# A change to a kernel

A Trainium2 kernel in Tile for eight cores. Each change is traced through the code before it is run; then its result is given, and at the end why.

## The inputs

From the reference program:

~~~python
kernel_name = 'mk_flamingo_gated_d1_seqx_r4_f8da83'
~~~

The reference program's inputs, by name, type and shape, before any split over the cores:

~~~text
x: bfloat16 [64, 128, 256]
ctx_1024: bfloat16 [64, 128, 256]
g_xattn: bfloat16 [1]
g_ffn: bfloat16 [1]
L0_ffn_w_router: bfloat16 [256, 16]
L0_ffn_b_router: bfloat16 [16]
L0_ffn_w1: bfloat16 [1024, 256]
L0_ffn_b1: bfloat16 [1024]
L0_ffn_w2: bfloat16 [256, 1024]
L0_ffn_b2: bfloat16 [256]
~~~

## The kernel

This version passes the check below.

~~~python
import numpy as np
from concourse import bass, mybir
from concourse.libnrt import get_dma_mask_from_physical, logical_to_physical_core_id, PhysicalAddress
BF = mybir.dt.bfloat16
F32 = mybir.dt.float32
ALU = mybir.AluOpType
AF = mybir.ActivationFunctionType
ENG = mybir.EngineType
NB, S, D, H, NH, NE = 8, 128, 256, 1024, 16, 16
NC = 8
BIG = -1.0e30
LIM = 300.0
def input_shard_spec():
    sh = (("core_a", "core_b", "hbm"), None, None)
    return {"x": sh, "ctx_1024": sh}
def _consts(nc):
    import ml_dtypes
    ident = np.eye(128, dtype=np.float32)
    p = np.arange(128)
    par = np.stack([(p // 16) % 2 == 0, (p // 16) % 2 == 1], axis=1).astype(np.float32)
    ind = np.zeros((16, H), np.float32)
    for e in range(NE):
        ind[e, 64 * e:64 * (e + 1)] = 1.0
    return (
        nc.inline_tensor(ident.astype(ml_dtypes.bfloat16), "ident_c"),
        nc.inline_tensor(par, "par_c"),
        nc.inline_tensor(ind.astype(ml_dtypes.bfloat16), "ind_c"),
    )
def kernel(tc, ins, outs):
    nc = tc.nc
    out = outs[0]
    x_d, c_d = ins["x"], ins["ctx_1024"]
    ident_d, par_d, ind_d = _consts(nc)
    with (
        tc.sbuf_pool(name="const", bufs=1) as cp,
        tc.sbuf_pool(name="work", bufs=3) as wp,
        tc.sbuf_pool(name="pt", bufs=3) as ptp,
        tc.psum_pool(name="ps", bufs=2) as sp,
        tc.psum_pool(name="pm", bufs=1) as mp,
    ):
        ident = cp.tile([128, 128], BF, name="ident")
        par = cp.tile([128, 2], F32, name="par")
        ind = cp.tile([128, H], BF, name="ind")
        mks = [cp.tile([128, 128], BF, name=f"mk{i}") for i in range(3)]
        xt = [cp.tile([128, 2, D], BF, name=f"x{i}") for i in range(4)]
        vt = [cp.tile([128, 2, D + 16], BF, name=f"v{i}") for i in range(4)]
        w1n = cp.tile([128, 8, D], BF, name="w1n")
        w2n = cp.tile([128, 2, H], BF, name="w2n")
        wr = cp.tile([128, 2, NE], BF, name="wr")
        br = cp.tile([128, NE], BF, name="br")
        b2 = cp.tile([128, D], BF, name="b2")
        g = cp.tile([128, 2], BF, name="g")
        xv = x_d[:, :, :].rearrange("b s d -> s b d")
        cv = c_d[:, :, :].rearrange("b s d -> s b d")
        w1v = ins["L0_ffn_w1"][:, :].rearrange("(c p) d -> p c d", p=128)
        nc.scalar.dma_start(out=w1n[:, 0:4, :], in_=w1v[:, 0:4, :])
        nc.scalar.preload_act_table_set("natural_log_exp_and_others")
        nc.sync.dma_start(out=xt[0][:, 0, :], in_=xv[:, 0, :])
        nc.sync.dma_start(out=ident[:], in_=ident_d[:, :])
        nc.sync.dma_start(out=vt[0][:, 0, 0:D], in_=cv[:, 0, :])
        nc.sync.dma_start(out=xt[0][:, 1, :], in_=xv[:, 1, :])
        nc.sync.dma_start(out=par[:], in_=par_d[:, :])
        nc.sync.dma_start(out=w1n[:, 4:8, :], in_=w1v[:, 4:8, :])
        nc.sync.dma_start(out=vt[0][:, 1, 0:D], in_=cv[:, 1, :])
        nc.sync.dma_start(out=xt[1][:], in_=xv[:, 2:4, :])
        nc.sync.dma_start(out=w2n[:], in_=ins["L0_ffn_w2"][:, :].rearrange("(c p) h -> p c h", p=128))
        nc.gpsimd.memset(ind[:], 0.0)
        for i in range(4):
            nc.gpsimd.memset(vt[i][:, :, D:D + 16], 1.0)
        nc.gpsimd.dma_start(out=g[:, 0:1], in_=ins["g_xattn"][:].unsqueeze(0).to_broadcast([128, 1]))
        nc.gpsimd.dma_start(out=g[:, 1:2], in_=ins["g_ffn"][:].unsqueeze(0).to_broadcast([128, 1]))
        nc.gpsimd.dma_start(out=wr[:], in_=ins["L0_ffn_w_router"][:, :].rearrange("(c p) e -> p c e", p=128))
        nc.gpsimd.dma_start(out=b2[:], in_=ins["L0_ffn_b2"][:].unsqueeze(0).to_broadcast([128, D]))
        nc.sync.dma_start(out=vt[1][:, :, 0:D], in_=cv[:, 2:4, :])
        nc.sync.dma_start(out=xt[2][:], in_=xv[:, 4:6, :])
        nc.sync.dma_start(out=ind[1:17, :], in_=ind_d[:, :])
        nc.sync.dma_start(out=ind[0:1, :], in_=ins["L0_ffn_b1"][:].unsqueeze(0))
        nc.sync.dma_start(out=br[:], in_=ins["L0_ffn_b_router"][:].unsqueeze(0).to_broadcast([128, NE]))
        nc.sync.dma_start(out=vt[2][:, :, 0:D], in_=cv[:, 4:6, :])
        nc.sync.dma_start(out=xt[3][:], in_=xv[:, 6:8, :])
        nc.sync.dma_start(out=vt[3][:, :, 0:D], in_=cv[:, 6:8, :])
        tg = cp.tile([128, 2], F32, name="tg")
        eps = cp.tile([128, 1], F32, name="eps")
        ones = cp.tile([128, 128], BF, name="ones")
        wrf = cp.tile([128, 2, NE], F32, name="wrf")
        wrh = cp.tile([128, 2, 2, NE], BF, name="wrh")
        w1T = cp.tile([128, 2, H], BF, name="w1T")
        w2T = cp.tile([128, 8, D], BF, name="w2T")
        recv = cp.tile([128, NC, NB, D], BF, name="recv")
        yo = [cp.tile([128, 2, D], BF, name=f"yo{i}") for i in range(4)]
        mv1 = [cp.tile([128, 2, 2], F32, name=f"mv1_{i}") for i in range(4)]
        nm1 = [cp.tile([128, 2], F32, name=f"nm1_{i}") for i in range(4)]
        rs1 = [cp.tile([128, 2], F32, name=f"rs1_{i}") for i in range(4)]
        xh = [cp.tile([128, D], BF, name=f"xh{b}") for b in range(NB)]
        bank = {"o": "a", "tx": "a", "lp": "a", "mT": "c", "hp0": "b", "tq": "d", "hp1": "c", "y": "d"}
        def mtile(name, tag=None):
            return mp.tile([128, 512], F32, name=name, tag=tag or bank[name])
        def mtile_bf(name, tag=None):
            return mp.tile([128, 1024], BF, name=name, tag=tag or bank[name])
        def X(b):
            return xt[b // 2][:, b % 2, :]
        def V(b):
            return vt[b // 2][:, b % 2, :]
        st = {}
        def ln1_stats_v(i, js=(0, 1)):
            for j in js:
                s6 = wp.tile([128, 6], F32, name="s6")
                nc.vector.bn_stats(s6[:], xt[i][:, j, :])
                yield
                nc.vector.bn_aggr(mv1[i][:, j, :], s6[:])
                yield
            w = slice(js[0], js[-1] + 1)
            nc.vector.tensor_scalar(nm1[i][:, w], mv1[i][:, w, 0], -1.0, None, ALU.mult)
            yield
        def ln1_stats_a(i, js=(0, 1)):
            w = slice(js[0], js[-1] + 1)
            nc.scalar.activation(rs1[i][:, w], mv1[i][:, w, 1], AF.Ln, bias=eps[:])
            nc.scalar.activation(rs1[i][:, w], rs1[i][:, w], AF.Exp, scale=-0.5)
        def ln1_stats(i, js=(0, 1)):
            for _ in ln1_stats_v(i, js):
                pass
            ln1_stats_a(i, js)
        def mvn(v):
            if ("mvn", v) not in st:
                st["mvn", v] = wp.tile([128, 2, 2], F32, name="mvn")
            return st["mvn", v]
        def ln1_next(b):
            s6 = wp.tile([128, 6], F32, name="s6")
            nc.vector.bn_stats(s6[:], X(b))
            yield
            mv = mvn(b - 4)
            nc.vector.bn_aggr(mv[:, 1, :], s6[:])
            yield
            nm = wp.tile([128, 1], F32, name="nmn")
            nc.vector.tensor_scalar(nm[:], mv[:, 1, 0:1], -1.0, None, ALU.mult)
            st["nm", b] = nm
            yield
        def ln1_apply(b, eng):
            i, j = b // 2, b % 2
            if b >= 4:
                eng.tensor_scalar(xh[b][:], X(b), st.pop(("nm", b))[:], st.pop(("rs", b))[:], ALU.add, ALU.mult)
                return
            eng.tensor_scalar(xh[b][:], X(b), nm1[i][:, j:j + 1], rs1[i][:, j:j + 1], ALU.add, ALU.mult)
        def warm(n):
            p = mtile("o")
            for _ in range(n):
                nc.tensor.matmul(p[:], lhsT=ones[:], rhs=ones[:, 0:1].to_broadcast([128, 512]), start=True, stop=True)
        def T_pe(b):
            p = mtile_bf("tq")
            for c in range(2):
                nc.tensor.transpose(p[:, 128 * c:128 * c + 128], xh[b][:, 128 * c:128 * c + 128], ident[:])
            for c in range(2):
                nc.tensor.transpose(p[:, 256 + 128 * c:384 + 128 * c], V(b)[:, 128 * c:128 * c + 128], ident[:])
            st["tq", b] = p
        def T_ev(b):
            p = st.pop(("tq", b))
            kT = wp.tile([128, 2, 128], BF, name="kT")
            qT = wp.tile([128, 2, 2, 128], BF, name="qT")
            pq = p[:, 0:256].rearrange("p (c q) -> p c q", c=2)
            nc.vector.tensor_scalar(qT[:, :, 0, :], pq, par[:, 0:1], None, ALU.mult)
            yield
            nc.vector.tensor_scalar(qT[:, :, 1, :], pq, par[:, 1:2], None, ALU.mult)
            yield
            nc.vector.tensor_copy(kT[:], p[:, 256:512].rearrange("p (c q) -> p c q", c=2))
            st["qk", b] = (qT, kT)
            yield
        def S_pe(b, ts=(0, 1)):
            qT, kT = st["qk", b]
            for t in ts:
                st["s", b, t] = sp.tile([128, 8, 128], F32, name="s")
            for c in range(2):
                for t in ts:
                    for g2 in range(2):
                        r = 32 * (2 * t + g2)
                        nc.tensor.matmul(
                            st["s", b, t][:, 4 * g2 + 2 * c:4 * g2 + 2 * c + 2, :],
                            lhsT=kT[r:r + 32, c, :], rhs=qT[r:r + 32, c, :, :],
                            start=True, stop=True, tile_position=(r, 0))
            if 1 in ts:
                del st["qk", b]
        def S_exp(b, t):
            P = ptp.tile([128, 8, 128], BF, name=f"P{t}")
            nc.scalar.activation(P[:], st.pop(("s", b, t))[:], AF.Exp, scale=0.25)
            st["P", b, t] = P
        def S_mask(b, t):
            P = st["P", b, t]
            nc.gpsimd.affine_select(out=P[:], in_=P[:], pattern=[[0, 8], [1, 128]], compare_op=ALU.is_ge,
                                    fill=0.0, base=0, channel_multiplier=-1)
        def PV_pe(b, t):
            if t == 0:
                st["o", b] = mtile("o")
            o = st["o", b]
            P = st.pop(("P", b, t))
            for i in range(8):
                g2, c, eo = (i >> 2) & 1, (i >> 1) & 1, i & 1
                h = 8 * c + 2 * (2 * t + g2) + eo
                rhs = V(b)[:, 16 * h:D + 16].rearrange("p (n d) -> p n d", d=16)[:, ::(16 - h), :]
                nc.tensor.matmul(o[:, 32 * h:32 * h + 32], lhsT=P[:, i, :], rhs=rhs, start=True, stop=True)
        def PV_ev(b):
            o = st.pop(("o", b))
            ov = o[:].rearrange("p (h n d) -> p h n d", h=16, n=2)
            a = wp.tile([128, D], BF, name="a")
            rd = wp.tile([128, 16, 1], F32, name="rd")
            nc.vector.reciprocal(rd[:], ov[:, :, 1, 0:1])
            yield
            nc.vector.scalar_tensor_tensor(a[:].rearrange("p (h d) -> p h d", h=16), ov[:, :, 0, :], tg[:, 0:1],
                                           rd[:].to_broadcast([128, 16, 16]), ALU.mult, ALU.mult)
            yield
            x1 = wp.tile([128, D], BF, name="x1")
            nc.vector.tensor_tensor(x1[:], a[:], X(b), ALU.add)
            st["x1", b] = [x1]
            yield
            s6 = wp.tile([128, 6], F32, name="s6f")
            mv = mvn(b)
            nc.vector.bn_stats(s6[:], x1[:])
            st["x1", b] += [mv]
            yield
            nc.vector.bn_aggr(mv[:, 0, :], s6[:])
            yield
            x1b = wp.tile([128, D], BF, name="x1b")
            nc.vector.tensor_tensor(x1b[:], x1[:], b2[:], ALU.add)
            st["x1b", b] = x1b
            yield
        def PV_rs(b):
            mv = st["x1", b][1]
            n = 2 if b + 4 < NB and ("nm", b + 4) in st else 1
            lnv = wp.tile([128, 2], F32, name="lnv")
            rr = wp.tile([128, 2], F32, name="rr")
            r2g = wp.tile([128, 1], F32, name="r2g")
            mk = mks[b % 3]
            nc.scalar.activation(lnv[:, 0:n], mv[:, 0:n, 1], AF.Ln, bias=eps[:])
            nc.scalar.activation(rr[:, 0:n], lnv[:, 0:n], AF.Exp, scale=-0.5)
            r2 = rr[:, 0:1]
            if n == 2:
                st["rs", b + 4] = rr[:, 1:2]
            st["x1", b] += [r2, mk, r2g]
            yield
            nc.scalar.activation(mk[:, 0:1], lnv[:, 0:1], AF.Exp, scale=0.5)
            nc.scalar.activation(mk[:, 32:33], mv[:, 0, 0:1], AF.Copy)
            nc.scalar.activation(r2g[:], rr[:, 0:1], AF.Copy, scale=tg[:, 1:2])
            yield
        def X_pe(b):
            x1 = st["x1", b][0]
            p = mtile_bf("tx")
            for c in range(2):
                nc.tensor.transpose(p[:, 128 * c:128 * c + 128], x1[:, 128 * c:128 * c + 128], ident[:])
            st["tx", b] = p
        def X_ev(b):
            xT = wp.tile([128, 2, 128], BF, name="xT")
            nc.vector.tensor_copy(xT[:], st.pop(("tx", b))[:, 0:256].rearrange("p (c q) -> p c q", c=2))
            st["xT", b] = xT
        def R_pe(b):
            xT = st["xT", b]
            lp = mtile("lp", "d" if b == 0 else None)
            for c in range(2):
                for l in range(2):
                    nc.tensor.matmul(lp[:, 0:16], lhsT=xT[:, c, :], rhs=wrh[:, l, c, :], start=(c + l == 0),
                                     stop=(c + l == 2))
            st["lp", b] = lp
        def R_ev(b):
            _, _, r2, mk, _ = st["x1", b]
            lg = wp.tile([128, 16], F32, name="lg")
            nc.vector.scalar_tensor_tensor(lg[:], st.pop(("lp", b))[:, 0:16], r2, br[:], ALU.mult, ALU.add)
            yield
            m8 = wp.tile([128, 8], F32, name="m8")
            nc.vector.max(m8[:], lg[:])
            yield
            nc.vector.tensor_scalar(mk[:, 1:17], lg[:], m8[:, 3:4], BIG, ALU.is_lt, ALU.mult)
            yield
        def M_pe(b):
            p = mtile_bf("mT", "d" if b == 0 else None)
            nc.tensor.transpose(p[:, 0:128], st["x1", b][3][:], ident[:])
            st["mT", b] = p
        def M_ev(b):
            mT = wp.tile([128, 128], BF, name="mTs")
            nc.vector.tensor_copy(mT[:], st.pop(("mT", b))[:, 0:128])
            st["mTs", b] = mT
        def F1_pe(b, half, jjs=(0, 1, 2, 3)):
            xT, mT = st["xT", b], st["mTs", b]
            if jjs[0] == 0:
                st["hp", b, half] = mtile(f"hp{half}")
            hp = st["hp", b, half]
            for jj in jjs:
                j = 4 * half + jj
                for c in range(2):
                    nc.tensor.matmul(hp[:, 128 * jj:128 * jj + 128], lhsT=w1T[:, c, 128 * j:128 * j + 128],
                                     rhs=xT[:, c, :], start=(c == 0), stop=False)
                nc.tensor.matmul(hp[:, 128 * jj:128 * jj + 128], lhsT=ind[:, 128 * j:128 * j + 128], rhs=mT[:],
                                 start=False, stop=True)
        def F1_ev(b, half):
            hT = wp.tile([128, 4, 128], BF, name=f"hT{half}")
            nc.scalar.activation(hT[:], st.pop(("hp", b, half))[:].rearrange("p (j q) -> p j q", j=4), AF.Relu)
            st["hT", b, half] = hT
        def F2_pe(b, half):
            if half == 0:
                st["y", b] = mtile("y")
            hT = st.pop(("hT", b, half))
            for jj in range(4):
                j = 4 * half + jj
                nc.tensor.matmul(st["y", b][:, 0:256], lhsT=hT[:, jj, :], rhs=w2T[:, j, :], start=(j == 0), stop=(j == 7))
        def F2_ev(b, dst=None):
            dst = yo[b // 2][:, b % 2, :] if dst is None else dst
            _, _, _, _, r2g = st.pop(("x1", b))
            nc.vector.scalar_tensor_tensor(dst, st.pop(("y", b))[:, 0:256], r2g[:], st.pop(("x1b", b))[:], ALU.mult, ALU.add)
        def W1(k):
            p = mtile_bf("tw", "cb"[k])
            st[f"w1{k}"] = p
            for c in range(2):
                for j in range(4):
                    nc.tensor.transpose(p[:, 512 * c + 128 * j:512 * c + 128 * j + 128],
                                        w1n[:, 4 * k + j, 128 * c:128 * c + 128], ident[:])
            yield
            nc.vector.tensor_copy(w1T[:, :, 512 * k:512 * k + 512], p[:].rearrange("p (c h) -> p c h", c=2))
            yield
        def W2(j2):
            p = mtile_bf("tw", "cb"[j2])
            st[f"w2{j2}"] = p
            for jj in range(4):
                j = 4 * j2 + jj
                for c in range(2):
                    nc.tensor.transpose(p[:, 256 * jj + 128 * c:256 * jj + 128 * c + 128],
                                        w2n[:, c, 128 * j:128 * j + 128], ident[:])
            yield
            dst, src = w2T[:, 4 * j2:4 * j2 + 4, :], p[:].rearrange("p (j d) -> p j d", j=4)
            nc.scalar.copy(dst, src)
            yield
        def WS(k):
            p = mtile("ws", "cb"[k])
            for c in range(2):
                nc.tensor.matmul(p[:], lhsT=ones[:], rhs=w1T[:, c, 512 * k:512 * k + 512], start=(c == 0),
                                 stop=(c == 1))
            yield
            nc.scalar.activation(ind[32:33, 512 * k:512 * k + 512], p[32:33, :], AF.Copy, scale=-256.0)
            yield
        def WR():
            p = mtile("wc", "d")
            for c in range(2):
                nc.tensor.matmul(p[:, 0:16], lhsT=ones[:], rhs=wr[:, c, :], start=(c == 0), stop=(c == 1))
            yield
            for c in range(2):
                nc.vector.tensor_tensor(wrf[:, c, :], wr[:, c, :], p[:, 0:16], ALU.subtract)
            yield
            nc.vector.tensor_copy(wrh[:, 0, :, :], wrf[:])
            yield
            nc.vector.tensor_tensor(wrh[:, 1, :, :], wrf[:], wrh[:, 0, :, :], ALU.subtract)
            yield
        def gates():
            nc.vector.tensor_scalar(tg[:], tg[:], 1.0, None, ALU.add)
            yield
            nc.vector.reciprocal(tg[:], tg[:])
            yield
            nc.vector.tensor_scalar(tg[:], tg[:], -2.0, 1.0, ALU.mult, ALU.add)
            yield
        def S_safe(b, t):
            qT, kT = st["qk", b]
            s = sp.tile([128, 8, 128], F32, name="s")
            for g2 in range(2):
                r = 32 * (2 * t + g2)
                for c in range(2):
                    for eo in range(2):
                        nc.tensor.matmul(s[:, 4 * g2 + 2 * c + eo, :], lhsT=qT[r:r + 32, c, eo, :],
                                         rhs=kT[r:r + 32, c, :], start=True, stop=True, tile_position=(r, 0))
            sc = ptp.tile([128, 8, 128], F32, name="sc")
            nc.vector.tensor_copy(sc[:], s[:])
            nc.gpsimd.affine_select(out=sc[:], in_=sc[:], pattern=[[0, 8], [-1, 128]], compare_op=ALU.is_ge,
                                    fill=-3.0e38, base=0, channel_multiplier=1)
            nm = wp.tile([128, 8], F32, name="nmx")
            nc.vector.tensor_reduce(nm[:], sc[:], mybir.AxisListType.X, ALU.max)
            nc.vector.tensor_scalar(nm[:], nm[:], -0.25, None, ALU.mult)
            Q = ptp.tile([128, 8, 128], BF, name="Q")
            for i in range(8):
                nc.scalar.activation(Q[:, i, :], sc[:, i, :], AF.Exp, bias=nm[:, i:i + 1], scale=0.25)
            p = mtile_bf("qt", "d")
            for i in range(8):
                nc.tensor.transpose(p[:, 128 * i:128 * i + 128], Q[:, i, :], ident[:])
            P = ptp.tile([128, 8, 128], BF, name=f"P{t}")
            nc.vector.tensor_copy(P[:], p[:].rearrange("p (i q) -> p i q", i=8))
            st["P", b, t] = P
        def fallback():
            st.clear()
            for b in range(NB):
                T_pe(b)
                for _ in T_ev(b):
                    pass
                for t in range(2):
                    S_safe(b, t)
                del st["qk", b]
                PV_pe(b, 0)
                PV_pe(b, 1)
                for _ in PV_ev(b):
                    pass
                X_pe(b)
                X_ev(b)
                for _ in PV_rs(b):
                    pass
                R_pe(b)
                for _ in R_ev(b):
                    pass
                M_pe(b)
                M_ev(b)
                for h in range(2):
                    F1_pe(b, h)
                    F1_ev(b, h)
                for h in range(2):
                    F2_pe(b, h)
                F2_ev(b, yall[:, b, :])
            with tc.collective(replica_groups=[list(range(8))], shared_outs=[recv[:]], sems=1) as c2:
                c2.remote_dma_broadcast_einops(recv[:].rearrange("p r b d -> p r (b d)"),
                                               yall[:].rearrange("p b d -> p (b d)"), remote_sem=c2.sems[0],
                                               repeat="R p f -> S p R f")
                c2.wait_inc(c2.sems[0], 16, acquire=[recv[:]])
            for r in range(NC):
                nc.sync.dma_start(out=ovw[:, r, :, :], in_=recv[:, r, :, :])
        ovw = out[:, :, :].rearrange("(r b) s d -> s r b d", r=NC)
        phys = [logical_to_physical_core_id(n) for n in range(128)]
        pieces = [(0, 2, 0, D), (2, 4, 0, D), (4, 6, 0, D), (6, 7, 0, D), (7, 8, 0, D // 2), (7, 8, D // 2, D)]
        def send(k):
            b0, b1, d0, d1 = pieces[k]
            src = yo[b0 // 2][:, b0 % 2:b0 % 2 + b1 - b0, d0:d1]
            for arm in tc.SwitchCoreId([ENG.Pool, ENG.SP], n=128):
                r = arm.logical % 8
                root = phys[arm.logical - r]
                if r:
                    pa = PhysicalAddress.from_phys(root)
                    cc.remote_dma(recv[:, r, b0:b1, d0:d1], src, remote_sem=cc.sems[k], pid=pa.pnc,
                                  routing_id=pa.rid, dma_engine_mask=get_dma_mask_from_physical(int(arm), root))
                else:
                    if k == 0:
                        cc.wait_entry_barrier(synchronizes=[])
                    nc.sync.dma_start(out=ovw[:, 0, b0:b1, d0:d1], in_=src)
                    inc = sum(bin(get_dma_mask_from_physical(phys[arm.logical + q], root)).count("1")
                              for q in range(1, 8))
                    cc.wait_inc(cc.sems[k], inc, acquire=[recv[:, 1:8, b0:b1, d0:d1]])
                    for b in range(b0, b1):
                        nc.sync.dma_start(out=ovw[:, 1:8, b, d0:d1], in_=recv[:, 1:8, b, d0:d1])
        ctr = cp.tile([128, 2, D], BF, name="ctr")
        flag = cp.tile([128, 32], BF, name="flag")
        flags = cp.tile([128, NC, 32], BF, name="flags")
        yall = cp.tile([128, NB, D], BF, name="yall")
        fi = cp.tile([1, 1], mybir.dt.int32, name="fi")
        def guard_sq(i):
            src = vt[i][:, :, 0:D]
            st["sq", i] = cp.tile([128, 2, D], BF, name=f"sq{i}")
            nc.gpsimd.tensor_tensor(st["sq", i][:], src, src, ALU.mult)
        def guard_max(i):
            nc.vector.tensor_tensor(ctr[:], st["sq", i][:], st["sq", 0][:] if i == 1 else ctr[:], ALU.max)
        def guard_flag():
            m = wp.tile([128, D], BF, name="gm")
            h = wp.tile([128, NH], F32, name="gh")
            hm = wp.tile([128, 1], F32, name="ghm")
            nc.vector.tensor_tensor(m[:], ctr[:, 0, :], ctr[:, 1, :], ALU.max)
            yield
            nc.vector.tensor_reduce(h[:], m[:].rearrange("p (h d) -> p h d", h=NH), mybir.AxisListType.X, ALU.add)
            nc.vector.tensor_reduce(hm[:], h[:], mybir.AxisListType.X, ALU.max)
            nc.vector.tensor_scalar(flag[:], hm[:].to_broadcast([128, 32]), LIM, None, ALU.is_gt)
        def guard_send():
            cc.remote_dma_broadcast_einops(flags[:], flag[:], remote_sem=cc.sems[len(pieces)], repeat="R p f -> S p R f")
        def guard_any():
            cc.wait_inc(cc.sems[len(pieces)], 16, acquire=[flags[:]])
            p = mtile("fl", "b")
            nc.tensor.matmul(p[0:1, 0:256], lhsT=ones[:, 0:1], rhs=flags[:].rearrange("p r f -> p (r f)"), start=True, stop=True)
            fs = wp.tile([1, 1], F32, name="fs")
            nc.vector.tensor_reduce(fs[:], p[0:1, 0:256], mybir.AxisListType.X, ALU.add)
            nc.vector.tensor_scalar(fi[:], fs[:], 0.0, None, ALU.is_gt)
        with tc.collective(replica_groups=[list(range(8))], shared_outs=[recv[:], flags[:]], sems=len(pieces) + 1) as cc:
            with tc.manual_schedule(engines={ENG.PE, ENG.Activation, ENG.DVE, ENG.Pool}):
                nc.vector.memset(eps[:], 1e-5)
                for m in mks:
                    nc.gpsimd.memset(m[:], 0.0)
                nc.vector.memset(ones[:], 1.0 / 256)
                def go(g, n=9):
                    for _ in range(n):
                        if next(g, 1):
                            break
                w10, w11, w20, w21, ws0, ws1, wc = W1(0), W1(1), W2(0), W2(1), WS(0), WS(1), WR()
                warm(6)
                ln1_stats(0, (0,))
                ln1_apply(0, nc.vector)
                T_pe(0)
                go(w10, 1)
                ln1_stats_v0 = ln1_stats_v(0, (1,))
                go(ln1_stats_v0)
                go(T_ev(0))
                ln1_stats_a(0, (1,))
                nc.scalar.copy(w1T[:, :, 0:512], st["w10"][:].rearrange("p (c h) -> p c h", c=2))
                nc.scalar.activation(tg[:], g[:], AF.Exp, scale=2.0)
                ln1_apply(1, nc.vector)
                S_pe(0)
                S_exp(0, 0)
                S_mask(0, 0)
                T_pe(1)
                go(ws0, 1)
                go(w11, 1)
                ga = gates()
                ls = ln1_stats_v(1)
                for _ in range(3):
                    go(ls, 1)
                    go(ga, 1)
                go(ls)
                go(T_ev(1))
                ln1_stats_a(1)
                S_exp(0, 1)
                S_mask(0, 1)
                S_pe(1, (0,))
                S_exp(1, 0)
                S_mask(1, 0)
                ln1_apply(2, nc.vector)
                ln1_apply(3, nc.vector)
                T_pe(2)
                S_pe(1, (1,))
                S_exp(1, 1)
                S_mask(1, 1)
                go(w11, 1)
                go(ws1, 1)
                go(T_ev(2))
                ln = ln1_next(4)
                go(ln, 1)
                go(ws0, 1)
                go(ws1, 1)
                PV_pe(0, 0)
                PV_pe(0, 1)
                go(wc, 1)
                pv = PV_ev(0)
                go(pv, 1)
                go(ln, 1)
                go(pv, 1)
                go(wc, 1)
                go(pv, 1)
                go(ln)
                go(pv, 1)
                go(wc, 1)
                go(pv, 1)
                S_pe(2, (0,))
                S_exp(2, 0)
                S_mask(2, 0)
                S_pe(2, (1,))
                go(w20, 1)
                X_pe(0)
                X_ev(0)
                go(wc)
                rs = PV_rs(0)
                go(rs)
                S_exp(2, 1)
                ln1_apply(4, nc.gpsimd)
                S_mask(2, 1)
                nc.gpsimd.tensor_scalar(b2[:], b2[:], tg[:, 1:2], None, ALU.mult)
                T_pe(3)
                go(w21, 1)
                PV_pe(1, 0)
                PV_pe(1, 1)
                go(T_ev(3))
                R_pe(0)
                re = R_ev(0)
                pw = PV_ev(1)
                go(pw, 4)
                go(re, 1)
                go(pw, 1)
                go(re)
                S_pe(3)
                X_pe(1)
                M_pe(0)
                go(ln1_next(5))
                M_ev(0)
                X_ev(1)
                nc.vector.tensor_copy(w2T[:, 4:8, :], st["w21"][:].rearrange("p (j d) -> p j d", j=4))
                go(w20, 1)
                rs = PV_rs(1)
                go(rs, 1)
                S_exp(3, 0)
                S_mask(3, 0)
                guard_sq(0)
                T_pe(4)
                F1_pe(0, 0)
                go(rs)
                F1_ev(0, 0)
                R_pe(1)
                re = R_ev(1)
                go(T_ev(4))
                go(re, 1)
                go(pv)
                go(re)
                go(pw)
                F1_pe(0, 1)
                go(ln1_next(6))
                gf = guard_flag()
                def last():
                    b = NB - 1
                    hp = st.pop(("hp", b, 1))
                    h0 = st.pop(("hT", b, 0))
                    h1 = wp.tile([128, 4, 128], BF, name="hT1")
                    hv = hp[:].rearrange("p (j q) -> p j q", j=4)
                    nc.vector.tensor_scalar(h1[:, 0:2, :], hv[:, 0:2, :], 0.0, None, ALU.max)
                    nc.scalar.activation(h1[:, 2:4, :], hv[:, 2:4, :], AF.Relu)
                    r2g = st.pop(("x1", b))[4]
                    x1b = st.pop(("x1b", b))
                    for k in range(2):
                        d = slice(128 * k, 128 * k + 128)
                        y = mtile("y", "da"[k])
                        for j in range(8):
                            nc.tensor.matmul(y[:, 0:128], lhsT=(h0 if j < 4 else h1)[:, j % 4, :], rhs=w2T[:, j, d],
                                             start=(j == 0), stop=(j == 7))
                        nc.vector.scalar_tensor_tensor(yo[3][:, 1, d], y[:, 0:128], r2g[:], x1b[:, d], ALU.mult, ALU.add)
                        send(4 + k)
                def step(v):
                    hv, hs, ht = v < NB, v + 2 < NB, v + 3 < NB
                    h1, h2 = v - 1 < NB, v >= 2
                    pv = te = re = rs = iter(())
                    if v == NB - 1:
                        pv = st.pop("pv7")
                    elif hv:
                        PV_pe(v, 0)
                        PV_pe(v, 1)
                        pv = PV_ev(v)
                    if h2:
                        F1_ev(v - 2, 1)
                    if v + 3 < NB:
                        ln1_apply(v + 3, nc.gpsimd)
                    if v < NB - 1:
                        go(pv, 2)
                    if h2:
                        F2_pe(v - 2, 0)
                    if h1:
                        M_pe(v - 1)
                        M_ev(v - 1)
                    if v < NB - 1:
                        go(pv, 1)
                    if 2 < v + 1 < NB:
                        S_exp(v + 1, 1)
                        S_mask(v + 1, 1)
                    if h2:
                        F2_pe(v - 2, 1)
                    if hs:
                        S_pe(v + 2)
                    if hv:
                        X_pe(v)
                    if v == NB - 1:
                        X_ev(v)
                    if h2:
                        F2_ev(v - 2)
                        if v - 2 in (1, 3, 5):
                            send((v - 2) // 2)
                        if v - 2 == 6:
                            send(3)
                    if hv:
                        go(pv, 1)
                        if v != NB - 1:
                            X_ev(v)
                        go(pv, 1)
                    if ht:
                        T_pe(v + 3)
                        te = T_ev(v + 3)
                    if hs:
                        S_exp(v + 2, 0)
                        S_mask(v + 2, 0)
                    if v <= 4:
                        guard_sq(v - 1)
                    if hv and v < NB - 1:
                        rs = PV_rs(v)
                        go(rs, 1)
                    if h1:
                        F1_pe(v - 1, 0)
                        F1_ev(v - 1, 0)
                    if v == NB - 1:
                        rs = PV_rs(v)
                        go(rs, 1)
                    go(rs)
                    go(te)
                    if v == NB - 3:
                        guard_max(3)
                        go(gf, 1)
                    if v == NB - 2:
                        go(gf)
                        guard_send()
                    if hv:
                        R_pe(v)
                        re = R_ev(v)
                    go(re, 1)
                    go(pv)
                    go(re)
                    if h1:
                        F1_pe(v - 1, 1)
                    if v == NB - 2:
                        PV_pe(v + 1, 0)
                        PV_pe(v + 1, 1)
                        st["pv7"] = PV_ev(v + 1)
                        go(st["pv7"], 3)
                    if v <= 2:
                        go(ln1_next(v + 5))
                    if 3 <= v <= 4:
                        guard_max(v - 2)
                for v in range(2, NB + 1):
                    step(v)
                last()
                guard_any()
        unsafe = nc.values_load(fi[0:1, 0:1], min_val=0, max_val=1)
        with tc.If(unsafe > 0):
            fallback()
~~~

## The check

Each version is built for the chip and then run in the instruction-level simulator with its race detector on. The run must end, and the outputs must be finite and agree with the reference within bounds. A version can fail by a data race, a semaphore race, a deadlock, NaN or inf, wrong values, a read of memory that it has not written, or a refusal by the build. The simulator fills memory that was never written with NaN and refuses most reads of bytes that still belong to an earlier tile. Tile gives a tile its slot at its first write; tiles of one tag take their slots in the order in which the code first writes them, while other ready work may be reordered; a deadlock over slots is found when the kernel is built.

## Change 1, to the kernel above

~~~diff
--- before.py
+++ after.py
@@ -120,25 +120,21 @@
             for _ in ln1_stats_v(i, js):
                 pass
             ln1_stats_a(i, js)
-        def mvn(v):
-            if ("mvn", v) not in st:
-                st["mvn", v] = wp.tile([128, 2, 2], F32, name="mvn")
-            return st["mvn", v]
         def ln1_next(b):
             s6 = wp.tile([128, 6], F32, name="s6")
             nc.vector.bn_stats(s6[:], X(b))
             yield
-            mv = mvn(b - 4)
-            nc.vector.bn_aggr(mv[:, 1, :], s6[:])
-            yield
-            nm = wp.tile([128, 1], F32, name="nmn")
-            nc.vector.tensor_scalar(nm[:], mv[:, 1, 0:1], -1.0, None, ALU.mult)
-            st["nm", b] = nm
+            mv = wp.tile([128, 2], F32, name="mvx")
+            nc.vector.bn_aggr(mv[:], s6[:])
+            st["mvx", b] = mv
             yield
         def ln1_apply(b, eng):
             i, j = b // 2, b % 2
             if b >= 4:
-                eng.tensor_scalar(xh[b][:], X(b), st.pop(("nm", b))[:], st.pop(("rs", b))[:], ALU.add, ALU.mult)
+                mv = st.pop(("mvx", b))
+                rs = wp.tile([128, 1], F32, name="rsx")
+                nc.gpsimd.tensor_scalar(rs[:], mv[:, 1:2], 1e-5, -0.5, ALU.add, ALU.pow)
+                eng.tensor_scalar(xh[b][:], X(b), mv[:, 0:1], rs[:], ALU.subtract, ALU.mult)
                 return
             eng.tensor_scalar(xh[b][:], X(b), nm1[i][:, j:j + 1], rs1[i][:, j:j + 1], ALU.add, ALU.mult)
         def warm(n):
@@ -211,11 +207,11 @@
             st["x1", b] = [x1]
             yield
             s6 = wp.tile([128, 6], F32, name="s6f")
-            mv = mvn(b)
+            mv = wp.tile([128, 2], F32, name="mvf")
             nc.vector.bn_stats(s6[:], x1[:])
             st["x1", b] += [mv]
             yield
-            nc.vector.bn_aggr(mv[:, 0, :], s6[:])
+            nc.vector.bn_aggr(mv[:], s6[:])
             yield
             x1b = wp.tile([128, D], BF, name="x1b")
             nc.vector.tensor_tensor(x1b[:], x1[:], b2[:], ALU.add)
@@ -223,20 +219,17 @@
             yield
         def PV_rs(b):
             mv = st["x1", b][1]
-            n = 2 if b + 4 < NB and ("nm", b + 4) in st else 1
-            lnv = wp.tile([128, 2], F32, name="lnv")
-            rr = wp.tile([128, 2], F32, name="rr")
+            lnv = wp.tile([128, 1], F32, name="lnv")
+            rr = wp.tile([128, 1], F32, name="rr")
             r2g = wp.tile([128, 1], F32, name="r2g")
             mk = mks[b % 3]
-            nc.scalar.activation(lnv[:, 0:n], mv[:, 0:n, 1], AF.Ln, bias=eps[:])
-            nc.scalar.activation(rr[:, 0:n], lnv[:, 0:n], AF.Exp, scale=-0.5)
+            nc.scalar.activation(lnv[:], mv[:, 1:2], AF.Ln, bias=eps[:])
+            nc.scalar.activation(rr[:], lnv[:], AF.Exp, scale=-0.5)
             r2 = rr[:, 0:1]
-            if n == 2:
-                st["rs", b + 4] = rr[:, 1:2]
             st["x1", b] += [r2, mk, r2g]
             yield
-            nc.scalar.activation(mk[:, 0:1], lnv[:, 0:1], AF.Exp, scale=0.5)
-            nc.scalar.activation(mk[:, 32:33], mv[:, 0, 0:1], AF.Copy)
+            nc.scalar.activation(mk[:, 0:1], lnv[:], AF.Exp, scale=0.5)
+            nc.scalar.activation(mk[:, 32:33], mv[:, 0:1], AF.Copy)
             nc.scalar.activation(r2g[:], rr[:, 0:1], AF.Copy, scale=tg[:, 1:2])
             yield
         def X_pe(b):
@@ -487,18 +480,15 @@
                 ln1_apply(1, nc.vector)
                 S_pe(0)
                 S_exp(0, 0)
-                S_mask(0, 0)
                 T_pe(1)
                 go(ws0, 1)
                 go(w11, 1)
                 ga = gates()
                 ls = ln1_stats_v(1)
-                for _ in range(3):
-                    go(ls, 1)
-                    go(ga, 1)
                 go(ls)
+                nc.gpsimd.tensor_scalar(rs1[1][:], mv1[1][:, :, 1], 1e-5, -0.5, ALU.add, ALU.pow)
                 go(T_ev(1))
-                ln1_stats_a(1)
+                S_mask(0, 0)
                 S_exp(0, 1)
                 S_mask(0, 1)
                 S_pe(1, (0,))
@@ -506,6 +496,7 @@
                 S_mask(1, 0)
                 ln1_apply(2, nc.vector)
                 ln1_apply(3, nc.vector)
+                go(ga)
                 T_pe(2)
                 S_pe(1, (1,))
                 S_exp(1, 1)
@@ -559,16 +550,16 @@
                 S_pe(3)
                 X_pe(1)
                 M_pe(0)
+                X_ev(1)
+                M_ev(0)
+                go(w20, 1)
+                nc.scalar.copy(w2T[:, 4:8, :], st["w21"][:].rearrange("p (j d) -> p j d", j=4))
+                S_exp(3, 0)
+                S_mask(3, 0)
                 go(ln1_next(5))
-                M_ev(0)
-                X_ev(1)
-                nc.vector.tensor_copy(w2T[:, 4:8, :], st["w21"][:].rearrange("p (j d) -> p j d", j=4))
-                go(w20, 1)
+                guard_sq(0)
                 rs = PV_rs(1)
                 go(rs, 1)
-                S_exp(3, 0)
-                S_mask(3, 0)
-                guard_sq(0)
                 T_pe(4)
                 F1_pe(0, 0)
                 go(rs)
~~~

### Trace

1. The diff by hunk.
   - `mvn` goes. `ln1_next` writes a new `mvx` tile [128, 2] and has two yields where it had three. `ln1_apply` for b >= 4 adds a Pool `ALU.pow` into a new tag `rsx`, then applies subtract and mult.
   - `PV_ev` puts mean and variance in a new tag `mvf` [128, 2].
   - `PV_rs` narrows `lnv` and `rr` to [128, 1] and drops the `n == 2` branch and the `("rs", b + 4)` key.
   - Prologue: `S_mask(0, 0)` moves later, `gates()` runs whole after `ln1_apply(3)`, and a Pool pow into `rs1[1]` replaces `ln1_stats_a(1)`.
   - Around b=1: `X_ev(1)` now precedes `M_ev(0)`, the `w21` copy moves from DVE to ACT, and `S_exp(3, 0)`, `S_mask(3, 0)`, `ln1_next(5)` and `guard_sq(0)` change place.

2. Generator counts for `ln1_next`. Is `st["mvx", b]` set before each `ln1_apply(b)`? For b=4, the first `go(ln, 1)` runs bn_stats; the second runs `nc.vector.bn_aggr(mv[:], s6[:])` and sets the key; `go(ln)` then finds the generator exhausted and `next(g, 1)` returns 1. `ln1_apply(4, nc.gpsimd)` comes later. For b=5, `go(ln1_next(5))` precedes step(2), which applies v+3 = 5. For b=6, `go(ln1_next(6))` precedes the step loop, and step(3) applies it. For b=7, step(2) runs `ln1_next(v+5)`, and step(4) applies it. Every pop finds its key.

3. Remaining names. Does any line still use `("nm", …)`, `("rs", …)` or `mvn`? The readers were `ln1_apply`, `PV_rs` and `PV_ev`, all rewritten. The local `rs = PV_rs(0)` in the prologue is a separate variable from the `rs` inside `ln1_apply`. Nothing dangles.

4. Arithmetic. Before: (x + (-mean)) * exp(-0.5 ln(var + eps)). Now `mv[:, 0:1]` is subtracted and the result multiplied by (var + 1e-5) ** -0.5. bn_aggr leaves mean in column 0 and variance in column 1, as `mv1[i][:, w, 0]` and `mv1[i][:, w, 1]` use them. The scalar is the second operand of subtract, so the result is x - mean. The base of the pow is at least about 1e-5, so no NaN arises there. The values agree.

5. Operand rules for the new Pool work. All operands are SBUF, F32 or BF, so the rule that GpSimd cannot touch PSUM is not involved. The two pointer scalars `mv[:, 0:1]` and `rs[:]` are both F32. `mv1[1][:, :, 1]` is [128, 2] with a step of two F32 elements, matching `rs1[1][:]`. Whether the Pool tensor_scalar takes `ALU.pow` the Trainium skill does not say; nothing printed forbids it. A small build risk stays with that operator.

6. The Pool write of `rs` followed at once by its read. The Trainium skill's GPSIMD page warns that consecutive Pool instructions are no barrier between Q7 cores when one reads partitions another core wrote. Here both instructions cover partitions 0 to 127 and each partition reads its own value, so core k consumes what core k wrote. Tile also tracks the RAW dependency on the tile `rsx`. The pair is ordered.

7. Slots of the new tags, three each in `wp`. `mvx` is written for 4, 5, 6, 7; the write for 7 in step(2) needs the slot of 4, whose last reader is the Pool apply of b=4 in the prologue. `rsx` is written for 4..7, and 7 needs 4, read by the Pool instruction directly after it. `mvf` for b needs b-3's readers, the ACT work in `PV_rs(b-3)`. For b=3, `PV_ev(3)` runs in step(3), after `PV_rs(0)` in the prologue. `rr` for b=3 needs `R_ev(0)`, also in the prologue. No wait points forward.

8. Prologue queue order. Pool: mask memsets, pow into `rs1[1]`, `S_mask(0,0)`, `S_mask(0,1)`. The pow waits for DVE `go(ls)`, five yields, all run, with `mv1[1]` written for j=0 and 1. DVE before that waits only on `ln1_stats_a(0, (1,))`, T_pe(0) and loads. DVE `ln1_apply(2)` waits on the pow, which depends on earlier DVE work only. `S_mask(0,0)` is needed first by `PV_pe(0, 0)`, much later. No cycle forms.

9. Is `tg` read before its gates now? `go(ga)` runs its three DVE operations after `ln1_apply(3)`. First readers: `PV_ev(0)` with `tg[:, 0:1]`, then `PV_rs(0)` and the Pool multiply of `b2`, all later in code order. ACT writes the initial `tg` before `S_exp(0, 0)`. The move is harmless.

10. The b=1 hunk, PSUM banks. PE order is S_pe(3), X_pe(1), M_pe(0), T_pe(4), F1_pe(0,0).
    - The two `s` slots for b=3 need `S_exp(2,0)` and `S_exp(2,1)`, both earlier on ACT.
    - X_pe(1) on tag a needs `o` of b=1 released, done by the second step of `go(pw, 4)`.
    - M_pe(0) on tag d needs `lp` of b=0 read by the first `go(re, 1)`, also earlier.
    - T_pe(4) on tag d needs `M_ev(0)`; DVE runs `X_ev(1)` then `M_ev(0)`, matching PE's order. It also needs `xh[4]`, whose inputs no longer come from ACT.
    - F1_pe(0,0) on tag b needs the `w21` tile released, now by ACT's copy.

11. ACT in that stretch: w20 copy, w21 copy, `S_exp(3,0)`, the first half of `PV_rs(1)`, the rest, `F1_ev(0,0)`. Both copies read banks filled by earlier PE transposes. `S_exp(3,0)` needs S_pe(3), placed before, and a fourth `P0` slot, released by `PV_pe(0,0)`. `PV_rs(1)` needs bn_aggr of b=1, reached by `go(pw, 4)` plus `go(pw, 1)`. ACT waits on nothing behind itself. The copy keeps BF PSUM input and SBUF output, like `W2`'s own ACT copy; ScalarE may read PSUM at any dtype.

12. `PV_rs` consumers. `st["x1", b]` still grows to [x1, mv, r2, mk, r2g], so `R_ev`'s five-way unpack and `last()`'s index 4 hold. `mk` columns 0 and 32 still get std and mean. In `fallback`, after `st.clear()`, `PV_ev` and `PV_rs` allocate their own `mvf`, `lnv` and `rr`, and no key from `ln1_next` is needed.

13. Guard path. `guard_sq(0)` runs on Pool after `S_mask(3,0)`; `guard_max(1)` in step(3) reads `sq` 0 and 1, and step(2) supplies 1. Semaphores and sends are untouched.

14. Weighing: no step found a fault. The riskiest new access is the Pool pair around `rsx`, closed by Tile's dependency and by equal partitions; the pow operator itself leaves a little doubt about a refusal. The forecast is that the version passes.

Verdict before the run: it passes the check (chance of passing: 88 in 100).

### Result

The version was refused by the build.

~~~text
AssertionError: tensor_scalar on nc.gpsimd: op0=add and op1=pow must each be one of bypass, add, subtract, mult, max, min, is_equal, is_gt, is_ge, is_le, is_lt, the Pool engine's TENSOR_SCALAR op set (neuron-cc: NCC_IXCG966 "Instruction engine check failed (Pool)"; a bit-vector op pair is a Vector-engine-only form there, NCC_IBIR766). not_equal and the bit-vector ops run on nc.vector.tensor_scalar; divide, pow, mod and abs_max on neither engine's tensor_scalar
~~~

## Trying a fix

The build refuses `tensor_scalar` on `nc.gpsimd` with op0=add and op1=pow: add is in the Pool set, pow is not, and the message says that pow is on neither engine's tensor_scalar. Step 5 of the trace left this open as a small build risk. Two added lines carry the pair: the one that writes `rs1[1][:]`, which the builder reaches first, and the one in `ln1_apply` for b >= 4. Mending one alone would leave the other, and moving them to `nc.vector` would not help. A repair has to supply (var + 1e-5) ** -0.5 from allowed operations. ScalarE's Ln with `eps` as bias, then Exp with scale -0.5, does so, as `ln1_stats_a` already does. Done in place, it keeps x's variance separate from `PV_rs`.

~~~diff
--- before.py
+++ after.py
@@ -134,5 +134,6 @@
                 mv = st.pop(("mvx", b))
                 rs = wp.tile([128, 1], F32, name="rsx")
-                nc.gpsimd.tensor_scalar(rs[:], mv[:, 1:2], 1e-5, -0.5, ALU.add, ALU.pow)
+                nc.scalar.activation(rs[:], mv[:, 1:2], AF.Ln, bias=eps[:])
+                nc.scalar.activation(rs[:], rs[:], AF.Exp, scale=-0.5)
                 eng.tensor_scalar(xh[b][:], X(b), mv[:, 0:1], rs[:], ALU.subtract, ALU.mult)
                 return
@@ -487,5 +488,5 @@
                 ls = ln1_stats_v(1)
                 go(ls)
-                nc.gpsimd.tensor_scalar(rs1[1][:], mv1[1][:, :, 1], 1e-5, -0.5, ALU.add, ALU.pow)
+                ln1_stats_a(1)
                 go(T_ev(1))
                 S_mask(0, 0)
~~~

No pow remains, and the Pool apply keeps subtract and mult, both in the printed set. The new ACT work reads `mvx` values that DVE writes earlier in code order, so the fixed queues gain no forward wait. `rsx` is written for 4 to 7 in three slots, and the Pool apply of 4 that frees the first comes in the prologue. The remaining risk is a fault in the reordered hunks that the refusal hid; their bank order traced clean. Chance of passing: 92 in 100.

The patched version passed the check.

The run confirms that without the two pow lines the build accepts the kernel and the check passes; the patched version was not run on a chip. The patch cures the fault for the check. It gives up the move of these powers to Pool: `ln1_stats_a(1)` is back, and each `ln1_apply` for b >= 4 adds two ScalarE activations. The reordered hunks passed only together, so none is proven alone.

## Why change 1 failed

The deciding rule comes from the build's message: both operators of a Pool `tensor_scalar` must be in that engine's set for the instruction. Before the change these lines were safe because the root was formed on ScalarE with `AF.Ln` and `AF.Exp`, and Pool's `tensor_scalar` calls used only add and mult.

On a chip. The build refuses this version, so no program exists and nothing reaches a chip.

The trace in hindsight. Step 5 went wrong. It checked memory spaces, dtypes and steps, but turned its own "nothing printed forbids it" into only "A small build risk". Step 14 then kept only "a little doubt about a refusal". The printed code gave a warning: the kernel before the change uses no `ALU.pow` anywhere. An operator new to the kernel, on an engine whose operator set had not been checked, deserved the main weight.

Step 11 says `S_exp(3,0)` needs "a fourth `P0` slot"; tag `P0` has three slots, and b=3 reuses that of b=0 once `PV_pe(0, 0)` has read it. The release named there is right. Step 3's list of readers leaves out `ln1_next`, which also called `mvn`; the diff rewrites it too. Step 8 says DVE waits "only" on `ln1_stats_a(0, (1,))`, T_pe(0) and loads, but `ln1_apply(0, nc.vector)` also waits on the ACT work of `ln1_stats(0, (0,))`; ACT issues that earlier, so no cycle follows.

To carry over. When a change moves arithmetic to `nc.gpsimd.tensor_scalar`, check each of its two operators against the Pool TENSOR_SCALAR set; `pow` is refused there, and by the message on the Vector engine's tensor_scalar too.
